# A change to a kernel

A Trainium2 kernel in raw Bass. Each change is traced through the code before it is run; then its result is given, and at the end why.

## The inputs

From the reference program:

~~~python
kernel_name = 'mk_gnn_resnorm_d1_gnn_r64_a62aba'
_drawn_inputs = setup_inputs
def setup_inputs(seed: int=0):
    np.random.seed(seed)
    _w = jnp.asarray
    def _rec_inputs():
        import jax
        import jax.numpy as jnp
        _gk = jax.random.key(seed)
        x = -0.0003713 + 1 * jax.random.normal(jax.random.fold_in(_gk, 1), (100000, 128), jnp.float32)
        src = jax.random.randint(jax.random.fold_in(_gk, 2), (50000,), 0, 100000, jnp.int32)
        dst = jnp.minimum((100000 * jax.random.uniform(jax.random.fold_in(_gk, 3), (50000,)) ** 2.0).astype(jnp.int32), 99999)
        _o = jnp.argsort(dst, stable=True)
        src = src[_o]
        dst = dst[_o]
        edge_attr_64 = 0.000155561 + 1.00019 * jax.random.normal(jax.random.fold_in(_gk, 11), (50000, 64), jnp.float32)
        return (x, src, dst, edge_attr_64)
    x, src, dst, edge_attr_64 = _rec_inputs()
    def _L0_gnn_setup():
        import jax, jax.numpy as jnp
        import numpy as np
        N, E, D, ED = (100000, 9375, 128, 64)
        RMS_EPS = 1.1920929e-07
        DEG_POWER = 0.5
        key = jax.random.key(seed)
        ks = jax.random.split(key, 12)
        s = 0.05
        return {'x': jax.random.normal(ks[0], (N, D), jnp.float32), 'edge_index': jax.random.randint(ks[1], (2, E), 0, N, jnp.int32), 'edge_attr': jax.random.normal(ks[2], (E, ED), jnp.float32), 'W1n': jax.random.normal(ks[3], (D, D), jnp.float32) * s, 'b1n': jnp.zeros((D,), jnp.float32), 'W2n': jax.random.normal(ks[4], (D, D), jnp.float32) * s, 'b2n': jnp.zeros((D,), jnp.float32), 'W1e': jax.random.normal(ks[5], (ED, D), jnp.float32) * s, 'b1e': jnp.zeros((D,), jnp.float32), 'W2e': jax.random.normal(ks[6], (D, D), jnp.float32) * s, 'b2e': jnp.zeros((D,), jnp.float32), 'gin_eps': jnp.float32(0.0), 'rms_w': jnp.ones((D,), jnp.float32)}
    _L0_gnn_all = _L0_gnn_setup()
    _L0_gnn_in = {k: v for k, v in _L0_gnn_all.items() if k in ('W1n', 'b1n', 'W2n', 'b2n', 'W1e', 'b1e', 'W2e', 'b2e', 'gin_eps', 'rms_w')}
    del _L0_gnn_all
    return {'x': x, 'src': src, 'dst': dst, 'edge_attr_64': edge_attr_64, 'L0_gnn_W1n': _L0_gnn_in['W1n'], 'L0_gnn_b1n': _L0_gnn_in['b1n'], 'L0_gnn_W2n': _L0_gnn_in['W2n'], 'L0_gnn_b2n': _L0_gnn_in['b2n'], 'L0_gnn_W1e': _L0_gnn_in['W1e'], 'L0_gnn_b1e': _L0_gnn_in['b1e'], 'L0_gnn_W2e': _L0_gnn_in['W2e'], 'L0_gnn_b2e': _L0_gnn_in['b2e'], 'L0_gnn_gin_eps': _L0_gnn_in['gin_eps'], 'L0_gnn_rms_w': _L0_gnn_in['rms_w']}
def setup_inputs(seed=0):
    import zlib
    import numpy as np
    out = dict(_drawn_inputs(seed))
    spreads = {'L0_gnn_b1n': (0.0, 0.413),
     'L0_gnn_b2n': (0.0, 0.1),
     'L0_gnn_b1e': (0.0, 2.0),
     'L0_gnn_b2e': (0.0, 2.0),
     'L0_gnn_rms_w': (1.0, 0.2)}
    factors = {'edge_attr_64': 6.833, 'L0_gnn_W1e': 6.826, 'L0_gnn_W2e': 5.415}
    for name, (base, spread) in spreads.items():
        noise = np.random.default_rng([zlib.crc32(name.encode()), seed]).standard_normal(out[name].shape)
        drawn = base * np.exp(spread * noise) if base else spread * noise
        out[name] = jnp.asarray(drawn.astype(out[name].dtype))
    for name, factor in factors.items():
        out[name] = (out[name] * factor).astype(out[name].dtype)
    return out
~~~

## The kernel

This version passes the check below. Parts that the changes do not touch are left out, as marked.

~~~python
import concourse.bass as bass
from concourse import mybir
from contextlib import ExitStack
class Count:
    def __init__(self, i, per, base, first=1):
        self.i, self.per, self.base, self.first = i, per, base, first
    def __add__(self, k):
        return Count(self.i, self.per, self.base + k, self.first)
    def __sub__(self, k):
        return Count(self.i, self.per, self.base - k, self.first)
    def __mul__(self, k):
        return Count(self.i, self.per * k, self.base * k, self.first)
    def __floordiv__(self, k):
        assert self.per % k == 0
        return Count(self.i, self.per // k, self.base // k, self.first)
    def value(self):
        return self.i * self.per + self.base if self.base >= 0 else self.i * self.per - -self.base
def build(nc, x, src, dst, edge_attr, W1n, b1n, W2n, b2n, W1e, b1e, W2e, b2e, gin_eps, rms_w, out):
    f32 = mybir.dt.float32
    bf16 = mybir.dt.bfloat16
    f16 = mybir.dt.float16
    i32 = mybir.dt.int32
    ALU = mybir.AluOpType
    ACT = mybir.ActivationFunctionType
    P = 128
    N, D = x.shape
    E, ED = edge_attr.shape
    RMS_EPS = 1.1920929e-07
    EPS_FLOOR = 1e-12
    LN_EPS = 1e-05
    TB = 4
    W = TB * P
    T = -(-E // P)
    BATCHES = -(-T // TB)
    BATCHES += BATCHES % 2
    CW = BATCHES * TB
    LAST_P = E - (P - 1) * T
    FIN_B, FIN_J = (T - 1) // TB, (T - 1) % TB
    assert 0 < LAST_P < T and FIN_B == BATCHES - 1 and FIN_J < TB - 1
    NO_NODE = 2 * N
    XS = 40
    HQ = 4
    SR = 4
    EB = 4
    DR = 4
    TEMPS = 8
    DRAIN = 7
    XN_FREE = 20
    ROWS = (P - 1) // 16 * 16
    SKIP = 1000000.0
    BIG = 65536.0
    HIGH = -(-N // P)
    HIGH += HIGH % 2
    HCH = -(-HIGH // P)
    DIGIT = 2048
    assert E < 65504 and (N + P) * 2 < 2 ** 24
    NPP = N // P
    NREM = N - NPP * P
    BN = 16
    SPB = BN // TB
    BLOCKS = -(-(NPP + 1) // BN)
    LASTC = NPP - (BLOCKS - 1) * BN
    assert 0 < LASTC < BN
    STEPS = SPB * BLOCKS
    XR, AR = 4, 4
    RR, ZR = 4, 16
    OUT_LAG = 6
    OR = 4
    SPLIT = BLOCKS - 4
    agg_d = nc.dram_tensor("agg_scratch", (N + P, D), f32)
    agg_rows = agg_d[:, :]
    with ExitStack() as ctx:
        def sb(name, shape, dt=f32):
            return ctx.enter_context(nc.sbuf_tensor(name, shape, dt))
        def sem(name):
            return ctx.enter_context(nc.semaphore(name))
        def sems(name, n):
            return [sem(f"{name}{i}") for i in range(n)]
        ident = sb("ident", [P, P])
        iota_i = sb("iota_i", [P, HIGH], i32)
        iota_h = sb("iota_h", [P, HIGH], f16)
        high_i = sb("high_i", [P, HCH], i32)
        high_no = sb("high_no", [P, HCH])
        ones_b = sb("ones_b", [P, P], bf16)
# ... lines 85 to 102 left out
        def sb(name, shape, dt=f32):
            return early.enter_context(nc.sbuf_tensor(name, shape, dt))
        xs = sb("xs", [P, XS, TB, D])
        src_x = sb("src_x", [P, CW], i32)
        dst_x = sb("dst_x", [P, T + 2], i32)
# ... lines 108 to 121 left out
        ds = sb("ds", [P, 2, TB])
        temps = [xs[:, XS - TEMPS + k, :, :].rearrange("p j d -> p (j d)")[:, 0:T] for k in range(TEMPS)]
        gidx, far, sca_f, eqn, new, fst, start, left = temps
        gidx_i = sb("gidx_i", [P, T], i32)
# ... lines 126 to 142 left out
        def sb(name, shape, dt=f32):
            return counting.enter_context(nc.sbuf_tensor(name, shape, dt))
# ... lines 145 to 152 left out
        def sb(name, shape, dt=f32):
            return summing.enter_context(nc.sbuf_tensor(name, shape, dt))
# ... lines 155 to 160 left out
        def sb(name, shape, dt=f32):
            return early.enter_context(nc.sbuf_tensor(name, shape, dt))
# ... lines 163 to 166 left out
        sums = sb("sums", [P, 2, TB, D])
        scaled = sb("scaled", [P, SR, TB, D])
        early.close()
        def sb(name, shape, dt=f32):
            return persistent.enter_context(nc.sbuf_tensor(name, shape, dt))
        res = sb("res", [P, RR, TB, D])
        on = sb("on", [P, OR, BN, D])
# ... lines 174 to 193 left out
        ps = [ctx.enter_context(nc.psum_tensor(f"bank{i}", [P, 512], f32)) for i in range(8)]
        src_padded = sem("src_padded")
        dst_padded = sem("dst_padded")
        src_in = sem("src_in")
        dst_in = sem("dst_in")
        before_in = sem("before_in")
        wts_in = sem("wts_in")
        bias_in = sem("bias_in")
        consts = sem("consts")
        ident_s = sem("ident_s")
        ident_hot = sem("ident_hot")
        zero_set = sem("zero_set")
        agg_zeroed = sems("agg_zeroed", 1)
        dchain = sem("dchain")
        bias_ready = sem("bias_ready")
        iota_set = sem("iota_set")
        dst_set = sem("dst_set")
        dst_cols = sem("dst_cols")
        src_parts = sem("src_parts")
        src_cols = sem("src_cols")
        high_turned = sem("high_turned")
        high_ready = sem("high_ready")
        high_spread = sem("high_spread")
        high_hot = sem("high_hot")
        steps_ready = sem("steps_ready")
        counted = sem("counted")
        cnt_ready = sem("cnt_ready")
        cnt_turned = sem("cnt_turned")
        digits_ready = sem("digits_ready")
        ends_ready = sem("ends_ready")
        ends_turned = sem("ends_turned")
        lengths_ready = sem("lengths_ready")
        dd_ready = sem("dd_ready")
        dd_scaled = sem("dd_scaled")
        lists_ready = sem("lists_ready")
        ea_in = sems("ea_in", 2)
        xs_in = sems("xs_in", XS)
        highq_ready = sem("highq_ready")
        picks_ready = sem("picks_ready")
        first_counted = sem("first_counted")
        second_counted = sem("second_counted")
        first_picked = sem("first_picked")
        deg_picked = sem("deg_picked")
        deg_floored = sem("deg_floored")
        deg_ready = sem("deg_ready")
        ds_ready = sem("ds_ready")
        eaT_done = sem("eaT_done")
        eaT_ready = sem("eaT_ready")
        h_done = sem("h_done")
        h_ready = sem("h_ready")
        m_done = sem("m_done")
        msg_ready = sem("msg_ready")
        weighed = sem("weighed")
        summed = sem("summed")
        scaled_ready = sem("scaled_ready")
        scattered = sems("scattered", SR)
        fin_summed = sem("fin_summed")
        fin_scaled = sem("fin_scaled")
        fin_added = sem("fin_added")
        xn_in = sems("xn_in", XR)
        ag_in = sems("ag_in", AR)
        ag_first = sems("ag_first", SPB)
        out_sent = sems("out_sent", OR)
        cT_done = sem("cT_done")
        cT_ready = sem("cT_ready")
        hn_done = sem("hn_done")
        hn_ready = sem("hn_ready")
        o_done = sem("o_done")
        w_set = sem("w_set")
        res_ready = sem("res_ready")
        ssq_ready = sem("ssq_ready")
        rms_ready = sem("rms_ready")
        xsc_ready = sem("xsc_ready")
        q_ready = sem("q_ready")
        z_ready = sem("z_ready")
        stats_ready = sem("stats_ready")
        parts_ready = sem("parts_ready")
        between_ready = sem("between_ready")
        total_ready = sem("total_ready")
        variance_ready = sem("variance_ready")
        mean_ready = sem("mean_ready")
        spread_ready = sem("spread_ready")
        rstd_ready = sem("rstd_ready")
        fin_ready = sem("fin_ready")
        fin_last = sem("fin_last")
        offset_ready = sem("offset_ready")
        fin_dve = sem("fin_dve")
        sp_passed = sem("sp_passed")
        pool_passed = sem("pool_passed")
        pe_passed = sem("pe_passed")
        block = ctx.enter_context(nc.Block())
        def at(n):
            return n.value() if isinstance(n, Count) else n
        def need(eng, s, value):
            if isinstance(value, Count):
                assert value.per * value.first + value.base > 0
            if not (isinstance(value, int) and value <= 0):
                eng.wait_ge(s, at(value))
        def apart(eng, passed):
            eng.sem_inc(passed, 1)
        def run(eng, total, unroll, step, tail=0, head=1, peel=0, begin=0):
            rounds = total // unroll - peel
            for n in range(begin, head * unroll):
                step(n, n % unroll)
            with eng.Fori(head, rounds) as i:
                for u in range(unroll):
                    step(Count(i, unroll, u, head), u)
            for n in range(rounds * unroll, total + tail):
                step(n, n % unroll)
        def live(n, total):
            return not isinstance(n, int) or 0 <= n < total
        def block_loads(B, ring):
            return (B // ring + 1 + (isinstance(B, int) and B == BLOCKS - 1)) * 16
        def ag_landed(B, slot):
            return block_loads(B, AR) - 16 * (slot == 0)
        def place(n, u):
            return n // SPB, (u // SPB) % XR, (u // SPB) % AR, (u % SPB) * TB
        ZERO_FIRST = 8
        ZERO_AHEAD = len(agg_zeroed)
        ZERO_DMAS = BLOCKS + 2
        EA_TAIL = BATCHES - LAST_P // (EB * TB) * EB
        WEIGHTS = 8
        def ea_rows(b):
            return max(0, min(EB * TB, LAST_P - b * EB * TB))
        def ea_dmas(b):
            return 1 if ea_rows(b) == EB * TB else 3 if ea_rows(b) else 2
        def ea_loaded(b):
            if isinstance(b, Count):
                return (b // (2 * EB) + 1) * 16
            return 16 * sum(ea_dmas(k) for k in range(b // EB % 2, b // EB + 1, 2))
        def plain(b):
            return min(TB, T - 1 - b * TB)
        x_main = x[0:NPP * P, :].rearrange("(p i) d -> p i d", p=P)
        ag_main = agg_d[0:NPP * P, :].rearrange("(p i) d -> p i d", p=P)
        out_main = out[0:NPP * P, :].rearrange("(p i) d -> p i d", p=P)
        @block.sync
        def _(sp):
            sp.dma_start(src_x[:, 0:LAST_P], bass.AP(src.tensor, 0, [[T, P], [1, LAST_P]])).then_inc(src_in, 16)
            sp.wait_ge(src_padded, 1)
            sp.dma_start(src_x[0:ROWS, LAST_P:T], bass.AP(src.tensor, LAST_P, [[T, ROWS], [1, T - LAST_P]])
                         ).then_inc(src_in, 16)
            sp.dma_start(src_x[ROWS:P - 1, LAST_P:T],
                         bass.AP(src.tensor, ROWS * T + LAST_P, [[T, P - 1 - ROWS], [1, T - LAST_P]])).then_inc(src_in, 16)
            sp.wait_ge(zero_set, 1)
            def zero(first, last):
                for k in range(first, min(last, BLOCKS)):
                    c, w = k * BN, min(BN, NPP - k * BN)
                    need(sp, agg_zeroed[k % ZERO_AHEAD], 16 * (k // ZERO_AHEAD))
                    sp.dma_start(ag_main[:, c:c + w, :], zeros[:, 0:w, :]).then_inc(agg_zeroed[k % ZERO_AHEAD], 16)
            zero(0, 2)
            for o, i in ((w1e[:, :], W1e), (w2e[:, :], W2e), (w1n[:, :], W1n), (w2n[:, :], W2n),
                         (b1e_c[:, :], b1e.rearrange("(p o) -> p o", o=1)),
                         (b1n_c[:, :], b1n.rearrange("(p o) -> p o", o=1)),
                         (rms_b[:, :], rms_w.rearrange("(o d) -> o d", o=1).partition_broadcast(P)),
                         (eps1[:, :], gin_eps.rearrange("(o d) -> o d", o=1).partition_broadcast(P))):
                sp.dma_start(o, i).then_inc(wts_in, 16)
            for lo, hi in ((1, 1 + ROWS), (1 + ROWS, P)):
                sp.dma_start(dst_x[lo:hi, 0:1], bass.AP(dst.tensor, lo * T - 1, [[T, hi - lo], [1, 1]]),
                             allow_slow_non_contiguous=True).then_inc(before_in, 16)
            for k, b2 in ((0, b2e), (1, b2n)):
                sp.dma_start(bias_r[:, k, :], b2.rearrange("(o d) -> o d", o=1).partition_broadcast(3)).then_inc(bias_in, 16)
            zero(2, ZERO_FIRST)
            def edge_loads(b):
                s, first, w, v = b % 2, b * EB * TB, min(EB * TB, T - b * EB * TB), ea_rows(b)
                def rows(lo, hi, n):
                    sp.dma_start(ea[lo:hi, s, 0:n, :].rearrange("p t d -> p (t d)"),
                                 bass.AP(edge_attr.tensor, (lo * T + first) * ED, [[T * ED, hi - lo], [1, n * ED]])
                                 ).then_inc(ea_in[s], 16)
                need(sp, eaT_done, (b - 1) * EB)
                if v == EB * TB:
                    rows(0, P, EB * TB)
                else:
                    rows(0, ROWS, w)
                    rows(ROWS, P - 1, w)
# ... lines 368 to 374 left out
            for b in range(2, -(-BATCHES // EB)):
                edge_loads(b)
            def load_block(tile, slot, whole, view, B, landed):
                if isinstance(B, int) and B == BLOCKS - 1:
                    sp.dma_start(tile[:, slot, 0:LASTC, :], view[:, B * BN:NPP, :]).then_inc(landed, 16)
                    sp.dma_start(tile[0:NREM, slot, LASTC, :], whole[NPP * P:N, :]).then_inc(landed, 16)
                else:
                    sp.dma_start(tile[:, slot, :, :], view[:, bass.ds(at(B * BN), BN), :]).then_inc(landed, 16)
            sp.wait_ge(msg_ready, BATCHES - XN_FREE)
            for B in range(XR):
# ... lines 385 to 388 left out
            def node_block(B, u):
# ... lines 390 to 397 left out
                if live(C, BLOCKS):
                    if isinstance(C, int) and C == BLOCKS - 1:
                        for k in range(SPB):
                            c, w = k * TB, min(TB, LASTC - k * TB)
                            sp.wait_ge(fin_ready, C * SPB + k + 1)
                            sp.wait_ge(fin_dve, k + 1)
                            sp.wait_ge(fin_last, C * SPB + min(k + 1, SPB - 1))
                            sp.dma_start(out_main[:, C * BN + c:C * BN + c + w, :], on[:, o, c:c + w, :]
                                         ).then_inc(out_sent[o], 16)
                        sp.dma_start(out[NPP * P:N, :], on[0:NREM, o, LASTC, :]).then_inc(out_sent[o], 16)
                    else:
                        need(sp, fin_ready, (C + 1) * SPB)
                        need(sp, fin_last, (C + 1) * SPB)
                        sp.dma_start(out_main[:, bass.ds(at(C * BN), BN), :], on[:, o, :, :]).then_inc(out_sent[o], 16)
            run(sp, BLOCKS, XR, node_block, tail=OUT_LAG, head=2)
            for o in range(OR):
                blocks = len(range(o, BLOCKS, OR))
                sp.wait_ge(out_sent[o], 16 * (blocks + SPB * int((BLOCKS - 1) % OR == o)))
        @block.gpsimd
        def _(pool):
            pool.memset(src_x[:, LAST_P:CW], 0).then_inc(src_padded, 1)
            pool.memset(ident[:, :], 0.0).then_inc(consts, 1)
            pool.memset(low_m[:, :], 1.0).then_inc(consts, 1)
            pool.memset(up_m[:, :], 1.0).then_inc(consts, 1)
            pool.iota(iota_i[:, :], pattern=[[1, HIGH]], base=0, channel_multiplier=0).then_inc(consts, 1)
            pool.wait_ge(consts, 3)
            pool.affine_select(out=ident[:, :], in_=ident[:, :], compare_op=ALU.not_equal, fill=1.0, base=0,
                               pattern=[[-1, P]], channel_multiplier=1).then_inc(ident_s, 1)
            pool.iota(high_i[:, :], pattern=[[P, HCH]], base=0, channel_multiplier=1).then_inc(consts, 1)
            pool.iota(gidx_i[:, :], pattern=[[1, T]], base=1, channel_multiplier=T).then_inc(consts, 1)
            pool.iota(fin_no_i[:, :], pattern=[[1, 1]], base=N, channel_multiplier=1).then_inc(consts, 1)
            pool.affine_select(out=low_m[:, :], in_=low_m[:, :], compare_op=ALU.is_gt, fill=0.0, base=0,
                               pattern=[[-1, P]], channel_multiplier=1).then_inc(consts, 1)
            pool.affine_select(out=up_m[:, :], in_=up_m[:, :], compare_op=ALU.is_gt, fill=0.0, base=0,
                               pattern=[[1, P]], channel_multiplier=-1).then_inc(consts, 1)
            pool.memset(ones_b[:, :], 1.0).then_inc(consts, 1)
            def gather(t):
                b, j = t // TB, t % TB
                if b == XS - TEMPS and j == 0:
                    pool.wait_ge(lists_ready, 1)
                if b >= XS and j == 0:
                    pool.wait_ge(msg_ready, b - XS + 1)
                pool.indirect_dma_start(out=xs[:, b % XS, j, :], out_offset=None, in_=x,
                                        in_offset=bass.IndirectOffsetOnAxis(ap=src_x[:, t:t + 1], axis=0)
                                        ).then_inc(xs_in[b % XS], 16)
            def scatter(t):
                b, j = t // TB, t % TB
                pool.wait_ge(scaled_ready, t + 1)
                pool.indirect_dma_start(out=agg_rows,
                                        out_offset=bass.IndirectOffsetOnAxis(ap=sca_i[:, t:t + 1], axis=0),
                                        in_=scaled[:, b % SR, j, :], in_offset=None,
                                        bounds_check=N - 1, oob_is_err=False).then_inc(scattered[b % SR], 16)
            pool.wait_ge(src_in, 48)
            ahead = XS * TB
            for t in range(ahead):
                gather(t)
            for k in range(ZERO_AHEAD):
                pool.wait_ge(agg_zeroed[k], 16 * len(range(k, ZERO_DMAS, ZERO_AHEAD)))
            beside = T - 1 - DRAIN * TB
            for t in range(T - 1):
                scatter(t)
                for g in range(t * (T - ahead) // beside, (t + 1) * (T - ahead) // beside):
                    if ahead + g < T:
                        gather(ahead + g)
            for s in range(SR):
                pool.wait_ge(scattered[s], 16 * sum(plain(b) for b in range(s, BATCHES, SR)))
            pool.wait_ge(fin_scaled, 1)
            pool.indirect_dma_start(out=agg_rows, out_offset=bass.IndirectOffsetOnAxis(ap=fin_i[:, 0:1], axis=0),
                                    in_=scaled[:, FIN_B % SR, FIN_J, :], in_offset=None, bounds_check=N + P - 1,
                                    oob_is_err=True, compute_op=ALU.add).then_inc(fin_added, 16)
            def node_step(n, u):
                m, s = n - 6, (u - 6) % 4
                if live(m, STEPS):
                    _, xsl, _, h = place(m, u - 6)
                    pool.wait_ge(rms_ready, at(m + 1))
                    need(pool, z_ready, m - 1)
                    apart(pool, pool_passed)
                    for j in range(TB):
                        last = pool.tensor_scalar(xsc[:, s % 2, j, :], xn[:, xsl, h + j, :], rms[:, s, j:j + 1], 1.0,
                                                  ALU.mult, ALU.mult)
                    last.then_inc(xsc_ready, 1)
                m, v = n - 18, (u - 18) % ZR
                if live(m, STEPS):
                    B, o, h = m // SPB, ((u - 18) // SPB) % OR, ((u - 18) % SPB) * TB
                    share = TB - 1 if not isinstance(B, int) or B < SPLIT else 2 if B < BLOCKS - 1 else 1
                    if h == 0:
                        pool.wait_ge(mean_ready, at(B + 1))
                        pool.wait_ge(rstd_ready, at(B + 1))
                        need(pool, out_sent[o], B // OR * 16)
                        apart(pool, pool_passed)
                    for j in range(share):
                        last = pool.tensor_scalar(on[:, o, h + j, :], z[:, v, j, :],
                                                  neg_mean[:, v // SPB, h + j:h + j + 1],
                                                  rstd[:, v // SPB, h + j:h + j + 1], ALU.add, ALU.mult)
                    last.then_inc(fin_ready, 1)
            run(pool, STEPS, SPB * XR, node_step, tail=18, head=3)
        @block.scalar
        def _(act):
            act.dma_start(dst_x[:, 1:LAST_P + 1], bass.AP(dst.tensor, 0, [[T, P], [1, LAST_P]])).then_inc(dst_in, 16)
            act.wait_ge(dst_padded, 1)
            act.dma_start(dst_x[0:ROWS, LAST_P + 1:T + 2],
                          bass.AP(dst.tensor, LAST_P, [[T, ROWS], [1, T + 1 - LAST_P]])).then_inc(dst_in, 16)
# ... lines 500 to 511 left out
            def spread_high(b, q):
                act.wait_ge(high_spread, at(b + 1))
                need(act, picks_ready, b - HQ + 1)
                act.activation(highq[:, q, :], ps[2][:, :], ACT.Copy).then_inc(highq_ready, 1)
# ... lines 516 to 519 left out
            def count_step(b, u):
                s = u % 2
                need(act, counted, b - 1)
                for j in range(TB):
                    act.activation(steps[:, s, j, :], iota_h[:, 0:P], ACT.Sign,
                                   bias=dst_step[:, bass.ds(at(b * TB + j), 1)]).then_inc(steps_ready, 1)
            run(act, BATCHES, 2, count_step)
            act.wait_ge(dst_in, 48)
            act.wait_ge(before_in, 32)
            act.activation(dst_f[:, :], dst_x[:, :], ACT.Copy).then_inc(dst_set, 1)
            act.wait_ge(lengths_ready, 2)
            act.activation(dd[:, :], length[:, :], ACT.Sqrt).then_inc(dd_ready, 1)
            act.activation(fin_dd[:, :], fin_len[:, :], ACT.Sqrt).then_inc(dd_ready, 1)
            def edge_step(b, u):
                if live(b, BATCHES):
                    act.wait_ge(eaT_done, at(b + 1))
                    need(act, h_done, b - 1)
                    act.activation(eaT[:, u % 2, :], ps[2][0:ED, :], ACT.Copy).then_inc(eaT_ready, 1)
                m, r = b - 3, (u - 3) % 2
                if live(m, BATCHES):
                    act.wait_ge(msg_ready, at(m + 1))
                    act.wait_ge(ds_ready, at(m + 1))
                    need(act, summed, (m - 1) * TB)
                    for j in range(TB):
                        last = act.activation(ps[6 + r][:, j * P:(j + 1) * P], msg[:, r, j, :], ACT.Copy,
                                              scale=ds[:, r, j:j + 1])
                    last.then_inc(weighed, 1)
                if live(b + 2, BATCHES):
                    spread_high(b + 2, (u + 2) % HQ)
                if live(b, BATCHES):
                    act.wait_ge(h_done, at(b + 1))
                    need(act, m_done, b - 1)
                    act.activation(he[:, u % 2, :], ps[3][:, :], ACT.Relu, bias=b1e_c[:, 0:1]).then_inc(h_ready, 1)
                m, r = b - 2, (u - 2) % 2
                if live(m, BATCHES):
                    act.wait_ge(deg_ready, at(m + 1))
                    act.activation(ds[:, r, :], deg[:, (u - 2) % DR, :], ACT.Sqrt).then_inc(ds_ready, 1)
                m, r, q = b - 5, (u - 5) % 2, (u - 5) % SR
                if live(m, BATCHES):
                    need(act, scattered[q], m // SR * 16 * TB)
                    for j in range(plain(m) if isinstance(m, int) else TB):
                        t = m * TB + j
                        act.wait_ge(summed, at(t + 1))
                        act.activation(scaled[:, q, j, :], sums[:, r, j, :], ACT.Copy, scale=dd[:, bass.ds(at(t), 1)]
                                       ).then_inc(scaled_ready, 1)
            act.wait_ge(dd_scaled, 1)
            act.wait_ge(wts_in, 16 * WEIGHTS)
            run(act, BATCHES, SR, edge_step, tail=5, head=3, peel=1)
            act.wait_ge(fin_summed, 1)
            act.activation(scaled[:, FIN_B % SR, FIN_J, :], ps[2][:, 0:D], ACT.Copy, scale=fin_dd[:, 0:1]
                           ).then_inc(fin_scaled, 1)
            def node_step(n, u):
                k, c = (n - 16) // SPB, ((u - 16) // SPB) % 4
                if u % SPB == 0 and live(k, BLOCKS):
                    act.wait_ge(variance_ready, at(k + 1))
                    need(act, rstd_ready, k - 1)
                    act.activation(spread[:, c % 2, :], variance[:, c % 2, :], ACT.Sqrt, bias=ln_eps[:, 0:1],
                                   scale=1.0 / D).then_inc(spread_ready, 1)
                m, v, s = n - 6, (u - 6) % ZR, (u - 6) % 4
                if live(m, STEPS):
                    act.wait_ge(ssq_ready, at(m + 1))
                    need(act, xsc_ready, m - 3)
                    act.activation(rms[:, s, :], ssq[:, v // SPB, s * TB:s * TB + TB], ACT.Sqrt, bias=rms_eps[:, 0:1],
                                   scale=1.0 / D).then_inc(rms_ready, 1)
                m, s = n - 2, (u - 2) % 2
                if live(m, STEPS):
                    act.wait_ge(cT_done, at(m + 1))
                    need(act, hn_done, m - 1)
                    act.activation(cT[:, s, :], ps[s][:, :], ACT.Copy).then_inc(cT_ready, 1)
                m, s = n - 3, (u - 3) % 2
                if live(m, STEPS):
                    act.wait_ge(hn_done, at(m + 1))
                    need(act, o_done, m - 1)
                    act.activation(hn[:, s, :], ps[2 + s][:, :], ACT.Relu, bias=b1n_c[:, 0:1]).then_inc(hn_ready, 1)
                m, v, s = n - 5, (u - 5) % ZR, (u - 5) % 4
                if live(m, STEPS):
                    act.wait_ge(res_ready, at(m + 1))
                    if s == 0:
                        need(act, variance_ready, m // SPB - 3)
                    for j in range(TB):
                        last = act.activation(squares[:, s, j, :], res[:, s, j, :], ACT.Square,
                                              accum_out=ssq[:, v // SPB, s * TB + j:s * TB + j + 1])
                    last.then_inc(ssq_ready, 1)
                m, v = n - 20, (u - 20) % ZR
                if live(m, STEPS):
                    B, o, h = m // SPB, ((u - 20) // SPB) % OR, ((u - 20) % SPB) * TB
                    share = 1 if not isinstance(B, int) or B < SPLIT else 2 if m < STEPS - 1 else 0
                    act.wait_ge(offset_ready, at(B + 1))
                    if h == 0:
                        need(act, out_sent[o], B // OR * 16)
                    for j in range(TB - share, TB):
                        last = act.activation(on[:, o, h + j, :], z[:, v, j, :], ACT.Identity,
                                              bias=offset[:, v // SPB, h + j:h + j + 1],
                                              scale=rstd[:, v // SPB, h + j:h + j + 1])
                    if share:
                        last.then_inc(fin_last, 1)
            run(act, STEPS, SPB * XR, node_step, tail=20, head=3)
        @block.vector
        def _(dve):
            done = [0]
            def link(ins):
                done[0] += 1
                ins.then_inc(dchain, 1)
                dve.wait_ge(dchain, done[0])
# ... lines 624 to 640 left out
            def count_step(b, u):
                s = u % 2
                need(dve, counted, b - 1)
                for j in range(TB):
                    dve.tensor_scalar(oh_hi[:, s, j, :], iota_h[:, :], dst_hi[:, bass.ds(at(b * TB + j), 1)], None,
                                      ALU.is_equal).then_inc(high_hot, 1)
# ... lines 647 to 666 left out
            def pick_column(s, q, c):
                return dve.tensor_scalar(picks[:, s, c, :], highq[:, q, :], high_no[:, c:c + 1], None, ALU.is_equal)
            def pick_columns(b):
                dve.wait_ge(highq_ready, b + 1)
                for c in range(HCH):
                    last = pick_column(b % 2, b % HQ, c)
                last.then_inc(picks_ready, 1)
# ... lines 674 to 728 left out
            link(dve.tensor_scalar(eps_abs[:, :], eps_abs[:, :], EPS_FLOOR, None, ALU.max))
            link(dve.scalar_tensor_tensor(eps1[:, :], eps_sign[:, :], -1.0, eps_abs[:, :], ALU.add, ALU.mult))
            dve.tensor_scalar(w1n[:, :], w1n[:, :], eps1[:, 0:1], None, ALU.mult)
            link(dve.reciprocal(eps_inv[:, :], eps1[:, :]))
            dve.wait_ge(dd_ready, 2)
            dve.tensor_scalar(dd[:, :], dd[:, :], eps_inv[:, 0:1], None, ALU.mult)
            dve.tensor_scalar(fin_dd[:, :], fin_dd[:, :], eps_inv[:, 0:1], None, ALU.mult).then_inc(dd_scaled, 1)
            dve.wait_ge(src_cols, 2)
            def degree(b, j):
                if j == 0:
                    dve.wait_ge(first_counted, b + 1)
                    need(dve, ds_ready, b - DR + 1)
                if j == TB // 2:
                    dve.wait_ge(second_counted, b + 1)
                bank, c = ps[j // (TB // 2)], j % (TB // 2) * 2 * P
                return dve.scalar_tensor_tensor(picked[:, j, :, :], iota_h[:, 0:P].unsqueeze(1).to_broadcast([P, 2, P]),
                                                src_lo[:, b * TB + j:b * TB + j + 1],
                                                bank[:, c:c + 2 * P].rearrange("p (d l) -> p d l", l=P),
                                                ALU.is_equal, ALU.mult, accum_out=deg[:, b % DR, j:j + 1])
            def floor_degrees(b):
                dve.wait_ge(deg_picked, b + 1)
                dve.tensor_scalar(deg[:, b % DR, :], deg[:, b % DR, :], 1.0, None, ALU.max).then_inc(deg_floored, 1)
            def invert_degrees(b):
                dve.wait_ge(deg_floored, b + 1)
                dve.reciprocal(deg[:, b % DR, :], deg[:, b % DR, :]).then_inc(deg_ready, 1)
            def sum_tile(b, j):
                s, t = b % 2, b * TB + j
                if j == 0:
                    dve.wait_ge(weighed, b + 1)
                    need(dve, scaled_ready, (b - 1) * TB)
                need(dve, summed, t)
                dve.scalar_tensor_tensor(sums[:, s, j, :], sums[:, (s - (j == 0)) % 2, (j - 1) % TB, :],
                                         cont[:, t:t + 1], ps[6 + s][:, j * P:(j + 1) * P],
                                         ALU.mult, ALU.add).then_inc(summed, 1)
            def messages(b):
                s = b % 2
                short = 16 * (TB - 1 - FIN_J) if b == FIN_B else 0
                dve.wait_ge(xs_in[b % XS], (b // XS + 1) * 16 * TB - short)
                dve.wait_ge(m_done, b + 1)
                need(dve, weighed, b - 1)
                dve.tensor_tensor(msg[:, s, :, :].rearrange("p j d -> p (j d)"), ps[4 + s][:, :],
                                  xs[:, b % XS, :, :].rearrange("p j d -> p (j d)"), ALU.add).then_inc(msg_ready, 1)
            for b in range(BATCHES + 4):
                picking, found, mixed, adding = b + 1 < BATCHES, 0 <= b - 1 < BATCHES, 0 <= b - 2 < BATCHES, b >= 4
                if picking:
                    dve.wait_ge(highq_ready, b + 2)
                    need(dve, second_counted, b)
                for c in range(HCH):
                    if picking:
                        column = pick_column((b + 1) % 2, (b + 1) % HQ, c)
                        if c == HCH - 1:
                            column.then_inc(picks_ready, 1)
                    if found:
                        if c == 0:
                            degree(b - 1, 2)
                        if c == 1:
                            degree(b - 1, 3).then_inc(deg_picked, 1)
                        if c == 2:
                            floor_degrees(b - 1)
                        if c == 3:
                            invert_degrees(b - 1)
                    if b < BATCHES:
                        if c == 4:
                            degree(b, 0)
                        if c == 5:
                            degree(b, 1).then_inc(first_picked, 1)
                    if adding and 2 <= c < 2 + TB and (b - 4) * TB + c - 2 < T:
                        sum_tile(b - 4, c - 2)
                    if mixed and c == HCH - 1:
                        messages(b - 2)
            dve.tensor_copy(ps[6][:, :].rearrange("p (j d) -> p j d", d=D),
                            rms_b[:, :].unsqueeze(1).to_broadcast([P, TB, D])).then_inc(w_set, 1)
            dve.wait_ge(w_set, 1)
            def node_step(n, u):
# ... lines 803 to 877 left out
        def _(pe):
# ... lines 879 to 886 left out
            def spread_high(b):
                need(pe, highq_ready, b)
                pe.matmul(ps[2][:, :], ident_h[0:BATCHES, bass.ds(at(b), 1)].to_broadcast([BATCHES, P]), high_b[:, :],
                          start=True, stop=True).then_inc(high_spread, 1)
            for b in range(2):
                spread_high(b)
            def count_step(b, u):
                s = u % 2
                for j in range(TB):
                    pe.wait_ge(high_hot, at(b * TB + j + 1))
                    pe.wait_ge(steps_ready, at(b * TB + j + 1))
                    first = isinstance(b, int) and b == 0 and j == 0
                    end = isinstance(b, int) and b == BATCHES - 1 and j == TB - 1
                    pe.matmul(ps[0][:, :], steps[:, s, j, :], oh_hi[:, s, j, 0:512], start=first, stop=end)
                    last = pe.matmul(ps[1][:, 0:HIGH - 512], steps[:, s, j, :], oh_hi[:, s, j, 512:HIGH],
                                     start=first, stop=end)
                last.then_inc(counted, 1)
# ... lines 904 to 911 left out
            def pick_counts(b, s, half):
                pe.wait_ge(picks_ready, at(b + 1))
                need(pe, deg_picked if half else first_picked, b)
                for j in range(TB // 2):
                    e = (half * TB // 2 + j) * P
                    for c in range(HCH):
                        last = pe.matmul(ps[half][:, j * 2 * P:(j + 1) * 2 * P], picks[:, s, c, e:e + P],
                                         digits[:, c, :, :].rearrange("p d l -> p (d l)"), start=c == 0,
                                         stop=c == HCH - 1)
                last.then_inc(second_counted if half else first_counted, 1)
            def edge_step(b, u):
                s, r = u % 2, (u - 1) % 2
                if live(b, BATCHES):
                    pe.wait_ge(ea_in[u // EB % 2], at(ea_loaded(b)))
                    need(pe, eaT_ready, b)
                    pe.wait_ge(highq_ready, at(b + 2) if live(b + 1, BATCHES) else BATCHES)
                    apart(pe, pe_passed)
                    for j in range(TB):
# ... lines 930 to 937 left out
                if live(b - 1, BATCHES):
                    need(pe, msg_ready, b - 2)
                    pe.matmul(ps[4 + r][:, :], ones_b[:, :], bias[:, 0, :, :].rearrange("p j d -> p (j d)"),
                              start=True, stop=False)
                    pe.wait_ge(h_ready, at(b))
                    for j in range(TB):
                        last = pe.matmul(ps[4 + r][:, j * P:(j + 1) * P], he[:, r, j * P:(j + 1) * P], w2e[:, :],
                                         start=False, stop=j == TB - 1)
                    last.then_inc(m_done, 1)
                if live(b, BATCHES):
# ... lines 948 to 956 left out
            pe.wait_ge(summed, T)
            pe.matmul(ps[2][:, 0:D], same[:, :], sums[:, FIN_B % 2, FIN_J, :], start=True, stop=True
                      ).then_inc(fin_summed, 1)
            def node_step(n, u):
                m, s = n - 4, (u - 4) % 2
                if live(m, STEPS):
                    need(pe, res_ready, m - 1)
                    pe.matmul(ps[4 + s][:, :], ones_b[:, :], bias[:, 1, :, :].rearrange("p j d -> p (j d)"),
                              start=True, stop=False)
                    pe.wait_ge(hn_ready, at(m + 1))
                    for j in range(TB):
                        last = pe.matmul(ps[4 + s][:, j * P:(j + 1) * P], hn[:, s, j * P:(j + 1) * P], w2n[:, :],
                                         start=False, stop=j == TB - 1)
                    last.then_inc(o_done, 1)
                m, s = n - 1, (u - 1) % 2
                if live(m, STEPS):
                    B, xsl, asl, h = place(m, u - 1)
                    pe.wait_ge(xn_in[xsl], at(block_loads(B, XR)))
                    need(pe, cT_ready, m - 1)
                    for j in range(TB):
                        pe.matmul(ps[s][:, j * P:(j + 1) * P], xn[:, xsl, h + j, :], ident[:, :], is_transpose=True,
                                  start=j == 0, stop=False)
                    if isinstance(m, int) and m < SPB:
                        pe.wait_ge(ag_first[m], 16)
                    else:
                        pe.wait_ge(ag_in[asl], at(ag_landed(B, asl)))
                    for j in range(TB):
                        last = pe.matmul(ps[s][:, j * P:(j + 1) * P], ag[:, asl, h + j, :], ident[:, :],
                                         is_transpose=True, start=False, stop=j == TB - 1)
                    last.then_inc(cT_done, 1)
                m, s = n - 2, (u - 2) % 2
                if live(m, STEPS):
                    pe.wait_ge(cT_ready, at(m + 1))
                    need(pe, hn_ready, m - 1)
                    pe.matmul(ps[2 + s][:, :], w1n[:, :], cT[:, s, :], start=True, stop=True).then_inc(hn_done, 1)
            run(pe, STEPS, SPB * XR, node_step, tail=4)
_INS = ['x', 'src', 'dst', 'edge_attr_64', 'L0_gnn_W1n', 'L0_gnn_b1n', 'L0_gnn_W2n', 'L0_gnn_b2n', 'L0_gnn_W1e',
        'L0_gnn_b1e', 'L0_gnn_W2e', 'L0_gnn_b2e', 'L0_gnn_gin_eps', 'L0_gnn_rms_w']
def kernel(**inputs):
# ... lines 996 to 998 left out
    from concourse.bass_utils import run_bass_kernel_spmd as _run
    nc = _bacc.Bacc("TRN2", target_bir_lowering=False, num_devices=1)
    arrays, args = {}, []
    for name in _INS:
# ... lines 1003 to 1005 left out
        args.append(nc.dram_tensor(f"in_{name}", a.shape, _mybir.dt.from_np(a.dtype), kind="ExternalInput").ap())
    out = nc.dram_tensor("out_0", arrays["in_x"].shape, _mybir.dt.float32, kind="ExternalOutput").ap()
    build(nc, *args, out)
    r = _run(nc, [arrays], core_ids=[0])
    return r.results[0]["out_0"]
~~~

## The check

Each version is built for the chip and then run in the instruction-level simulator with its race detector on. The run must end, and the outputs must be finite and agree with the reference within bounds. A version can fail by a data race, a semaphore race, a deadlock, NaN or inf, wrong values, a read of memory that it has not written, or a refusal by the build. The simulator fills memory that was never written with NaN and refuses most reads of bytes that still belong to an earlier tile.

## Change 1, to the kernel above

~~~diff
--- before.py
+++ after.py
@@ -45,6 +45,7 @@
     DR = 4
     TEMPS = 8
     DRAIN = 7
+    GATHERS_OUT, SCATTERS_OUT = 4, 3
     XN_FREE = 20
     ROWS = (P - 1) // 16 * 16
     SKIP = 1000000.0
@@ -431,18 +432,28 @@
             pool.affine_select(out=up_m[:, :], in_=up_m[:, :], compare_op=ALU.is_gt, fill=0.0, base=0,
                                pattern=[[1, P]], channel_multiplier=-1).then_inc(consts, 1)
             pool.memset(ones_b[:, :], 1.0).then_inc(consts, 1)
+            def xs_landed(t):
+                return 16 * (t // TB // XS * TB + t % TB + 1)
+            def scatters_landed(t):
+                return 16 * (t // TB // SR * TB + t % TB + 1)
             def gather(t):
                 b, j = t // TB, t % TB
                 if b == XS - TEMPS and j == 0:
                     pool.wait_ge(lists_ready, 1)
                 if b >= XS and j == 0:
                     pool.wait_ge(msg_ready, b - XS + 1)
+                g = t - GATHERS_OUT
+                if g >= 0:
+                    pool.wait_ge(xs_in[g // TB % XS], xs_landed(g))
                 pool.indirect_dma_start(out=xs[:, b % XS, j, :], out_offset=None, in_=x,
                                         in_offset=bass.IndirectOffsetOnAxis(ap=src_x[:, t:t + 1], axis=0)
                                         ).then_inc(xs_in[b % XS], 16)
             def scatter(t):
                 b, j = t // TB, t % TB
                 pool.wait_ge(scaled_ready, t + 1)
+                g = t - SCATTERS_OUT
+                if g >= 0:
+                    pool.wait_ge(scattered[g // TB % SR], scatters_landed(g))
                 pool.indirect_dma_start(out=agg_rows,
                                         out_offset=bass.IndirectOffsetOnAxis(ap=sca_i[:, t:t + 1], axis=0),
                                         in_=scaled[:, b % SR, j, :], in_offset=None,
~~~

### Trace

1. The diff, in order.
 - Constants: `GATHERS_OUT, SCATTERS_OUT = 4, 3`.
 - Two helpers on the gpsimd queue: `xs_landed(t)` and `scatters_landed(t)`, plain integer arithmetic.
 - `gather(t)`: a new wait on `xs_in[g // TB % XS]` with g = t-4, placed before the indirect DMA into `xs`.
 - `scatter(t)`: a new wait on `scattered[g // TB % SR]` with g = t-3, placed before the indirect DMA into `agg_rows`.
 - No buffer, PSUM bank, shape or DMA operand changes.

2. Sizes. E = 50000 gives T = 391. With TB = 4, BATCHES = 98, FIN_B = 97 and FIN_J = 2. XS = 40, SR = 4, and `ahead` = 160. Gathers run over t = 0..390 and scatters over t = 0..389. Both functions get Python integers from unrolled loops, so every new wait value is a constant. No SBUF is added and no operand is new.

3. Can a new gather wait ask for more than will arrive? At t = 4, g = 0: `xs_in[0]` >= 16*(0+0+1) = 16, and gathers 0..3 have been issued. At t = 164, g = 160, block 40, slot 0: 16*(1*4+0+1) = 80. Earlier users of the slot gave 64 and gather 160 adds 16. At t = 390, g = 386, block 96, slot 16: 16*(2*4+2+1) = 176, after 128 from blocks 16 and 56 and 48 from gathers 384..386. Each target is reachable from DMAs issued earlier on this same queue.

4. The same for scatters. At t = 3, g = 0: `scattered[0]` >= 16. At t = 19, g = 16, block 4: 16*(1*4+0+1) = 80. At t = 389, g = 386, block 96, slot 0: 16*(24*4+2+1) = 1584. Slot 0 has had 24 full blocks (1536), and 384..386 add 48. Reachable too.

5. Could the waits close a cycle with the other engines? Each new wait depends only on DMAs already issued, and those DMAs wait for nothing after issue. The gates `lists_ready`, `msg_ready` and `scaled_ready` keep their positions before them. Pool is delayed, but no engine must act in response to Pool for the waits to clear. No deadlock comes from these lines.

6. Does each wait identify one set of increments? At t = 4 the line is `pool.wait_ge(xs_in[g // TB % XS], xs_landed(g))` with target 16. By then gathers 0, 1, 2 and 3 have all been issued with `.then_inc(xs_in[b % XS], 16)` for b = 0. All four are on one semaphore, with up to 64 of increment outstanding, and nothing waited for between them. Gather 1 alone, or a mixture of the four, can bring the count to 16.

7. Does the queue order them? The Trainium skill's DMA page says a DMA's 16 is made of separate increments by engines that finish independently. It says nothing orders DMAs across the 16 engines, and that two DMAs in flight on one semaphore can meet a wait meant for the first. All of these are software-generated DMAs from one queue, and that issue order gives no completion order. So target 16 does not mean that gather 0 landed.

8. Middle trips. At t = 5 the target is 32 with gathers 1..3 possibly outstanding; at t = 6 it is 48. At t = 7, g = 3, the target is 64, the full count of the slot, which is unambiguous. So three of every four gather waits are partial. At t = 164 the target 80 is met while 160..163 all increment slot 0, the same shape.

9. Scatters: at t = 3, scatters 0, 1 and 2 have been issued on `scattered[0]`, and the target is 16. At t = 4, g = 1, the target is 32 while 0..3 have been issued. Same ambiguity, independent of step 8.

10. How do the printed older waits on these semaphores count? `messages` waits `(b // XS + 1) * 16 * TB - short`, the scaling step waits `m // SR * 16 * TB`, and the final Pool wait takes the full totals. Each takes everything issued into the slot so far, so only one set of increments can meet it. The new waits break that.

11. Is data damaged? The consumers still take full counts, and the new waits protect no bytes. Values, NaN and memory ordering are therefore as before.

12. Forecast: the first fault should be the wait at gather 4, where four DMAs compete to meet a target of 16. The situation arises on every schedule because the issue order is fixed. What remains uncertain is whether the detector treats one software queue's DMAs as ordered. A semaphore race is expected; no other failure is in sight.

Verdict before the run: it fails with a semaphore race (chance of passing: 20 in 100).

### Result

The version failed with a semaphore race.

~~~text
SemaphoreRace: Pool (I-428) waits for semaphore $136 xs_in0 >= 16, which can be met by Pool (I-416) (incremented it to 16) and also by Pool (I-425) (incremented it to 64): on hardware the wait may pass after either.
~~~

## Trying a fix

Step 6 found it: the wait `xs_in0 >= 16` (I-428) at gather 4 counts one of four outstanding block-0 gathers. I-416 brings the count to 16 and I-425 to 64. Step 9 has the scatter twin. Each wait must cover everything issued on its semaphore.

~~~diff
--- before.py
+++ after.py
@@ -443,7 +443,8 @@
                 if b >= XS and j == 0:
                     pool.wait_ge(msg_ready, b - XS + 1)
-                g = t - GATHERS_OUT
-                if g >= 0:
-                    pool.wait_ge(xs_in[g // TB % XS], xs_landed(g))
+                if t > 0 and t % GATHERS_OUT == 0:
+                    for g in range(t - GATHERS_OUT, t):
+                        if g % TB == TB - 1 or g == t - 1:
+                            pool.wait_ge(xs_in[g // TB % XS], xs_landed(g))
                 pool.indirect_dma_start(out=xs[:, b % XS, j, :], out_offset=None, in_=x,
                                         in_offset=bass.IndirectOffsetOnAxis(ap=src_x[:, t:t + 1], axis=0)
@@ -452,7 +453,8 @@
                 b, j = t // TB, t % TB
                 pool.wait_ge(scaled_ready, t + 1)
-                g = t - SCATTERS_OUT
-                if g >= 0:
-                    pool.wait_ge(scattered[g // TB % SR], scatters_landed(g))
+                if t > 0 and t % SCATTERS_OUT == 0:
+                    for g in range(t - SCATTERS_OUT, t):
+                        if g % TB == TB - 1 or g == t - 1:
+                            pool.wait_ge(scattered[g // TB % SR], scatters_landed(g))
                 pool.indirect_dma_start(out=agg_rows,
                                         out_offset=bass.IndirectOffsetOnAxis(ap=sca_i[:, t:t + 1], axis=0),
~~~

Every fourth gather and every third scatter now waits for all earlier ones, so the limits of 4 and 3 remain. Gather 4 asks for 64; scatter 3 asks for 48, and scatter 6 for 64 and 32. Each target equals all increments issued so far on its semaphore, and later ones follow the wait. Targets need only issued DMAs, so no deadlock is expected. The remaining risk is a fault hidden by the first. Chance of passing: 92 in 100.

The patched version passed the check.

The pass confirms the patched waits together, without testing either hunk alone; the patched version was not run on a chip. The fault is cured with more order than needed: gather 4 waits for gathers 0 to 3, so the sliding overlap is lost while both limits stay. "Each wait must cover everything issued" is too strict: an uncounted increment is also safe when ordered after the counted ones.

## Why change 1 failed

A wait for a count is safe if every uncounted increment is ordered after the wait or after the counted increments. The Trainium skill's page "DMA: Bandwidth & Descriptors" leaves completion across engines unordered. Full block counts, with slot reuse gated by `msg_ready` and `scaled_ready`, protected these semaphores before.

On a chip the ambiguity is real, but no bytes depend on the new waits; consumers still take full counts. An early pass would only loosen the cap on outstanding gathers or scatters. Not run.

The trace in hindsight. The forecast was right. Steps 6 and 7 decided it, and both hold. Recounted: targets 16, 80 and 176 for gathers, and 16, 80 and 1584 for scatters, all agree with the helpers. The doubt in step 12, whether the detector treats DMAs of one Pool queue as ordered, is settled for these gathers: it does not order their increments. Step 9's scatter ambiguity follows from the same arithmetic but was not reported; in the patched version each scatter wait counts everything issued on its semaphore. Step 11, that data is undamaged, agrees with the printed consumer waits; no run shows it. No deciding step rested on left-out lines.

To carry over. When a change adds a wait on a DMA semaphore, list every DMA in flight that increments it; unless the increments that the target leaves out are ordered after the wait or after those that it counts, the target does not say which DMA landed, even when all come from one queue.
